# A change to a kernel

A Trainium2 kernel in raw Bass. Each change is traced through the code before it is run; then its result is given, and at the end why.

## The inputs

From the reference program:

~~~python
kernel_name = 'mk_flamingo_gated_d1_seqx_r8_808dc8'
~~~

The reference program's inputs, by name, type and shape:

~~~text
x: float32 [2, 512, 128]
ctx_1024: float32 [2, 32, 128]
g_xattn: float32 [1]
g_ffn: float32 [1]
L0_xattn_Wq: float32 [128, 128]
L0_xattn_bq: float32 [128]
L0_xattn_Wk: float32 [128, 128]
L0_xattn_bk: float32 [128]
L0_xattn_Wv: float32 [128, 128]
L0_xattn_bv: float32 [128]
L0_xattn_Wo: float32 [128, 128]
L0_ffn_Wg: float32 [8, 128]
L0_ffn_W1: float32 [8, 128, 512]
L0_ffn_b1: float32 [8, 512]
L0_ffn_W2: float32 [8, 512, 128]
L0_ffn_b2: float32 [8, 128]
~~~

## The kernel

This version passes the check below. Parts that the changes do not touch are left out, as marked.

~~~python
from contextlib import ExitStack
import concourse.bass as bass
from concourse import mybir
ALU = mybir.AluOpType
ACT = mybir.ActivationFunctionType
AX = mybir.AxisListType
F32 = mybir.dt.float32
F16 = mybir.dt.float16
I32 = mybir.dt.int32
U32 = mybir.dt.uint32
BF16 = mybir.dt.bfloat16
LN_EPS = 1e-5
K_SCALE = 16.0
P_LOG_SCALE = 5.545177444479562
O_SCALE = 16.0
WO_SCALE = 16.0
W_SCALE = 256.0
H_SCALE = 16.0
B2_SCALE = 256.0
def gated_block(nc, x, ctx_in, g_xattn, g_ffn, Wq, bq, Wk, bk, Wv, bv, Wo, Wg, W1, b1, W2, b2, out):
    B, N, D = x.shape
    M = ctx_in.shape[1]
    H = 16
    HD = D // H
    E, _, I = W1.shape
    P = 128
    T = N // P
    G = H * M // P
    HG = H // G
    C = I // P
    VC = HG * HD + HG
    BIAS_ROWS = 33
    MAX_ROWS = 32 + H
    K2 = 2
    SPARE = (B * N * K2 - E) // P
    NB = E + SPARE
    RING = 7
    CAP = B * N
    CHUNKS = CAP // P
    RW = D + 2
    ID_AT, GATE_AT = D, D + 1
    ON_DVE = (4, 5, 6, 7)
    ON_POOL = (0, 1, 2, 3)
    W1_HI, W1_LO, W2_HI, W2_LO, B2_AT, B1_AT = 0, I, 2 * I, 3 * I, 4 * I, 4 * I + D
    WR = B1_AT + 2 * C
    B2_ROWS = 33
    assert (B, N, D, M, E, I) == (2, 512, 128, 32, 8, 512)
    R_WG, R_B1, R_ALL = 0, E, E + E * C
    C_SMALL = 2 * D
    assert NB * P >= B * N * K2 and SPARE == 15 and CHUNKS == 8
    with ExitStack() as stack:
        def sb(name, shape, dt):
            return stack.enter_context(nc.sbuf_tensor(name, shape, dt))
        def sem(name):
            return stack.enter_context(nc.semaphore(name))
        bank = [stack.enter_context(nc.psum_tensor(f"bank{i}", [P, 512], F32)) for i in range(8)]
        ones = sb("ones", [P, P], F32)
        ident = sb("ident", [P, P], F32)
        ident_b = sb("ident_b", [P, P], BF16)
        ones33 = sb("ones33", [BIAS_ROWS, P], F16)
        head_mask = sb("head_mask", [P, H], F32)
        group_mask = sb("group_mask", [P, G, HG], F32)
        neg_sel = sb("neg_sel", [MAX_ROWS, G, HG, M], BF16)
        expert_no = sb("expert_no", [P, E], F32)
        ident_h = sb("ident_h", [P, P], F16)
        before = sb("before", [P, P], F16)
        ones_h = sb("ones_h", [P, P], F16)
        b2_rows = sb("b2_rows", [P, P], F16)
        fills = sb("fills", [1, E, CHUNKS - 1], F32)
        below = sb("below", [1, E, E], F32)
        spare_no = sb("spare_no", [1, SPARE, E - 1], F32)
        spare_next = sb("spare_next", [1, SPARE], F32)
        x_sb = sb("x_sb", [P, B, T, D], F32)
        ctx_sb = sb("ctx_sb", [B * M, D], F32)
        wk_sb = sb("wk_sb", [P, D], F32)
        wvo_sb = sb("wvo_sb", [P, 2, D], F32)
        wq_sb = sb("wq_sb", [P, D], F32)
        smalls = sb("smalls", [R_ALL, D], F32)
# ... lines 79 to 122 left out
        zT = k_bd[:, :, :, :].rearrange("p b h m -> p b (h m)")
        rows = sb("rows", [P, B, T, K2, RW], U32)
        rows_h, rows_f, rows_i = (rows[:, :, :, :, :].bitcast(dt) for dt in (F16, F32, I32))
        logits = sb("logits", [P, B, T, E], F32)
        top8 = sb("top8", [P, B, T, E], F32)
        top8_at = sb("top8_at", [P, B, T, E], U32)
        pick = sb("pick", [P, B, T, K2, E], F16)
        chosen = sb("chosen", [P, B, T + 1, E], F16)
        chosen_n = sb("chosen_n", [P, T // 2, E], F16)
        gap = sb("gap", [P, B, T], F32)
        th = sb("th", [P, B, T], F32)
        picked = sb("picked", [P, T, K2, E], F32)
        inside = sb("inside", [P, T, K2], F32)
        slot = sb("slot", [P, B, T, K2], U32)
        fuller = sb("fuller", [1, E, CHUNKS - 1], F32)
        spares = sb("spares", [1, E], F32)
# ... lines 139 to 159 left out
        h_hi, h_lo = h_hl[:, 0], h_hl[:, 1]
        taken = [p_hi[:, b].rearrange("p g n -> p (g n)").bitcast(F32).rearrange("p (k t d) -> p k t d", t=T, k=K2)
                 for b in range(B)]
        o_blk = raw2[:, :, :].rearrange("p e i -> p (e i)")[:, 0:NB * D].rearrange("p (n d) -> p n d", n=NB)
# ... lines 164 to 166 left out
        sent = nc.dram_tensor("sent", [E * CAP, RW], U32).ap()
        made = nc.dram_tensor("made", [K2 * CAP + 4 * P, D], F32).ap()
        ld_x = [sem(f"ld_x{b}") for b in range(B)]
        ld_ctx, ld_wk, ld_wvo, ld_small, ld_wq, ld_bk, ld_bq, ld_bv, ld_g, ld_b2 = (
            sem(n) for n in ("ld_ctx", "ld_wk", "ld_wvo", "ld_small", "ld_wq", "ld_bk", "ld_bq", "ld_bv", "ld_g",
                             "ld_b2"))
        ld_w = [sem(f"ld_w{e}") for e in range(E)]
        stored = sem("stored")
        pool_step, w_step, max_consts, neg_sel_done, group_mask_done, route_consts, b2_cleared = (
            sem(n) for n in ("pool_step", "w_step", "max_consts", "neg_sel_done", "group_mask_done", "route_consts",
                             "b2_cleared"))
        wkT_ps, ctxT_ps, bq33_ps, turned_ps, kT_ps, v_ps, g_ps = (
            sem(n) for n in ("wkT_ps", "ctxT_ps", "bq33_ps", "turned_ps", "kT_ps", "v_ps", "g_ps"))
        ident_done, head_mask_done, sel33_done, ones33_done, warm_done, cleared_early = (
            sem(n) for n in ("ident_done", "head_mask_done", "sel33_done", "ones33_done", "warm_done",
                             "cleared_early"))
        wkT_done, ctxT_done, ctxT4_done, bq33_done, turned_done, tanh_done = (
            sem(n) for n in ("wkT_done", "ctxT_done", "ctxT4_done", "bq33_done", "turned_done", "tanh_done"))
        kbd_done, kq_ps, bias_row_ps, bias_col_ps = (
            sem(n) for n in ("kbd_done", "kq_ps", "bias_row_ps", "bias_col_ps"))
        kq_hi_done, kq_lo_done, bias_hi_done, bias_lo_done, bias_col_done, v_done = (
            sem(n) for n in ("kq_hi_done", "kq_lo_done", "bias_hi_done", "bias_lo_done", "bias_col_done",
                             "v_done"))
        v32_done, v_step, sums_done = sem("v32_done"), sem("v_step"), sem("sums_done")
        wo32_done, wo_hi_done, wo_lo_done = sem("wo32_done"), sem("wo_hi_done"), sem("wo_lo_done")
        dve_step = sem("dve_step")
        xln_done, xT_ps, x_hi_done, x_lo_done = (sem(n) for n in ("xln_done", "xT_ps", "x_hi_done", "x_lo_done"))
        var_done, rstd_done = sem("var_done"), sem("rstd_done")
        scores_ps, max_done, max_split, maxT_ps, maxT_done = (
            sem(n) for n in ("scores_ps", "max_done", "max_split", "maxT_ps", "maxT_done"))
        scoresT_ps, exp_done, p_hi_done, p_hi_dve, p_lo_done = (
            sem(n) for n in ("scoresT_ps", "exp_done", "p_hi_done", "p_hi_dve", "p_lo_done"))
        pv_ps, o_done, oT_ps, o_hi_done, o_lo_done, attn_ps = (
            sem(n) for n in ("pv_ps", "o_done", "oT_ps", "o_hi_done", "o_lo_done", "attn_ps"))
        zln_done, zT_ps, zT_dve, zT_act, rows_done = (
            sem(n) for n in ("zln_done", "zT_ps", "zT_dve", "zT_act", "rows_done"))
        logits_ps, pick_done, counted, gap_done, th_done, rank_ps, slot_done, spare_done = (
            sem(n) for n in ("logits_ps", "pick_done", "counted", "gap_done", "th_done", "rank_ps", "slot_done", "spare_done"))
        b2_hi_done, b2_done, b1_done = sem("b2_hi_done"), sem("b2_done"), sem("b1_done")
        cleared, zeros_done, no_token, rows_twice, weighed = (
            sem(n) for n in ("cleared", "zeros_done", "no_token", "rows_twice", "weighed"))
        scattered = [sem(f"scattered{b}") for b in range(B)]
        z_got = [sem(f"z_got{m}") for m in range((NB + 1) // 2)]
        spare_loaded = [sem(f"spare_loaded{j}") for j in range(RING)]
        put = sem("put")
        back = [[sem(f"back{b}_{k}") for k in range(K2)] for b in range(B)]
        w_hi_act, w_split, w_split_dve = sem("w_hi_act"), sem("w_split"), sem("w_split_dve")
        turn_ps, turn_done, up_ps, gelu_done, hi_done, lo_done, down_ps, o_kept = (
            sem(n) for n in ("turn_ps", "turn_done", "up_ps", "gelu_done", "hi_done", "lo_done", "down_ps", "o_kept"))
        out_done = sem("out_done")
        tok = x.rearrange("b (p t) d -> p b t d", t=T)
        out_tok = out.rearrange("b (p t) d -> p b t d", t=T)
        wkT_bank = bank[3][:, 0:D]
        turned_bank = bank[5][:, 0:C_SMALL + R_ALL]
        ctxT_bank = bank[1][:, 0:B * M]
        bq33_bank = bank[6][:, 0:BIAS_ROWS]
        kT_bank = bank[2][:, 0:B * M]
        g_bank = bank[5][:, C_SMALL + R_ALL:C_SMALL + R_ALL + 2]
        bias_col_bank = [bank[5], bank[7]]
        v_bank = bank[0][:, 0:B * D].rearrange("p (b d) -> p b d", b=B)
        kq_bank = [bank[4], bank[7]]
        bias_row_bank = [bank[6], bank[1]]
        xT_bank = [bank[0], bank[1]]
        scores_bank = [bank[2], bank[3]]
        scoresT_bank = [bank[4], bank[5]]
        maxT_bank = [bank[5], bank[7]]
        half_bank = [bank[0], bank[1]]
        zT_bank = [[bank[2], bank[3]], half_bank]
        route_bank = bank[6]
        up_bank = [bank[2], bank[3], bank[7]]
        turn_bank = [bank[4], bank[0]]
        down_bank = [bank[5], bank[1]]
        TURNS = [tuple(range(j, min(j + 2, NB))) for j in range(0, NB, 2)]
        P_HI_DVE = [(0, 0), (0, 2)]
        HALVES = [slice(0, N // 2), slice(N // 2, N)]
        block = stack.enter_context(nc.Block())
        @block.sync
        def _(sp):
            sp.dma_start(wk_sb[:, :], Wk).then_inc(ld_wk, 16)
            sp.dma_start(x_sb[:, 0], tok[:, 0]).then_inc(ld_x[0], 16)
            sp.dma_start(qkv_rows[:, 1, :], bk.rearrange("(a d) -> a d", a=1)).then_inc(ld_bk, 16)
            sp.dma_start(wq_sb[:, :], Wq).then_inc(ld_wq, 16)
            sp.dma_start(qkv_rows[:, 0, :], bq.rearrange("(a d) -> a d", a=1)).then_inc(ld_bq, 16)
            sp.dma_start(x_sb[:, 1], tok[:, 1]).then_inc(ld_x[1], 16)
            sp.dma_start(wvo_sb[:, 0, :], Wv).then_inc(ld_wvo, 16)
            sp.dma_start(wvo_sb[:, 1, :], Wo).then_inc(ld_wvo, 16)
            sp.dma_start(smalls[R_WG:R_WG + E, :], Wg).then_inc(ld_small, 16)
            sp.dma_start(smalls[R_B1:R_B1 + E * C, :], b1.rearrange("e (c i) -> (e c) i", i=P)).then_inc(ld_small, 16)
            sp.dma_start(g_row[0:1, 0:1], g_xattn.rearrange("(a d) -> a d", a=1)).then_inc(ld_g, 16)
            sp.dma_start(g_row[0:1, 1:2], g_ffn.rearrange("(a d) -> a d", a=1)).then_inc(ld_g, 16)
            sp.dma_start(qkv_rows[:, 2, :], bv.rearrange("(a d) -> a d", a=1)).then_inc(ld_bv, 16)
            for e in range(E):
                sp.dma_start(raw1[:, e, :], W1[e]).then_inc(ld_w[e], 16)
                sp.dma_start(raw2[:, e, :].rearrange("p (c d) -> p c d", c=C),
                             W2[e].rearrange("(c p) d -> p c d", p=P)).then_inc(ld_w[e], 16)
            sp.wait_ge(b2_cleared, 1)
            for r in (0, 32):
                sp.dma_start(b2_sb[r:r + 1, :, :], b2.rearrange("(a e) d -> a e d", a=1)).then_inc(ld_b2, 16)
            sp.wait_ge(no_token, 1)
            sp.dma_start(sent.rearrange("(p j r) c -> p j (r c)", p=P, r=4),
                         z_rows[:, 0:4, :].rearrange("p r c -> p (r c)").unsqueeze(1).to_broadcast(
                             [P, E * CAP // (4 * P), 4 * RW])).then_inc(cleared, 16)
            def spare(j):
                sp.wait_ge(spare_done, 1)
                return sp.value_load(spare_v[0:1, j:j + 1], min_val=0, max_val=E * CHUNKS - 1)
            def load_spare(j, v):
                if j == 0:
                    sp.wait_ge(b2_done, 1)
                    sp.wait_ge(b1_done, 1)
                    sp.wait_ge(w_split, 2 * len(ON_POOL))
                    sp.wait_ge(w_split_dve, 2 * len(ON_DVE))
                if j >= RING:
                    sp.wait_ge(down_ps, E + j - RING + 1)
                sp.dma_start(spare_raw[:, (j % RING) * WR // 2:(j % RING + 1) * WR // 2],
                             wall[:, bass.ds((v // CHUNKS) * (WR // 2), WR // 2)]).then_inc(spare_loaded[j % RING], 16)
            def spare_rows(j, v):
                sp.dma_start(z_rows[:, E + j, :], sent[bass.ds(v * P, P), :]).then_inc(z_got[(E + j) // 2], 16)
            first = []
            for j in range(RING):
                first.append(spare(j))
                load_spare(j, first[j])
            for b in range(B):
                sp.wait_ge(scattered[b], 16 * T * K2)
            for j in range(RING):
                spare_rows(j, first[j])
            for j in range(RING, SPARE):
                v = spare(j)
                spare_rows(j, v)
                load_spare(j, v)
            sp.wait_ge(put, 16 * NB)
            for b in range(B):
                sp.dma_start(taken[b][:, 0], made[b * N:(b + 1) * N, :].rearrange("(p t) d -> p t d", t=T)
                             ).then_inc(back[b][0], 16)
            sp.wait_ge(out_done, 1)
            sp.dma_start(out_tok[:, 0], out_sb[:, 0]).then_inc(stored, 16)
            sp.wait_ge(out_done, 3)
            sp.dma_start(out_tok[:, 1, T // 2:T], out_sb[:, 1, T // 2:T]).then_inc(stored, 16)
            sp.wait_ge(stored, 16 * 3)
        @block.gpsimd
        def _(pool):
            gp = nc.gpsimd
            gp.memset(ones[:, :], 1.0).then_inc(pool_step, 1)
            pool.wait_ge(pool_step, 1)
            gp.affine_select(out=ident[:, :], in_=ones[:, :], pattern=[[-1, P]], compare_op=ALU.is_equal, fill=0.0,
                             base=0, channel_multiplier=1).then_inc(ident_done, 1)
            gp.memset(sel33[:, :], 0.0).then_inc(pool_step, 1)
            gp.memset(head_mask[:, :], K_SCALE * HD ** -0.5).then_inc(pool_step, 1)
            gp.memset(neg_half[:, :], -0.5).then_inc(pool_step, 1)
            pool.wait_ge(pool_step, 4)
            for r in (0, 32):
                gp.memset(sel33[:, r:r + 1], 1.0).then_inc(sel33_done, 1)
            gp.affine_select(out=head_mask[:, :], in_=head_mask[:, :], pattern=[[-HD, H]], compare_op=ALU.is_ge,
                             fill=0.0, base=0, channel_multiplier=1).then_inc(pool_step, 1)
            pool.wait_ge(pool_step, 5)
            gp.affine_select(out=head_mask[:, :], in_=head_mask[:, :], pattern=[[HD, H]], compare_op=ALU.is_ge,
                             fill=0.0, base=HD - 1, channel_multiplier=-1).then_inc(head_mask_done, 1)
            gp.memset(ones33[:, :], 1.0).then_inc(ones33_done, 1)
            gp.memset(group_mask[:, :, :], 1.0).then_inc(pool_step, 1)
            gp.affine_select(out=ident_b[:, :], in_=ones[:, :], pattern=[[-1, P]], compare_op=ALU.is_equal, fill=0.0,
                             base=0, channel_multiplier=1).then_inc(max_consts, 1)
            gp.memset(max_hl[:, :, :, :], 0.0).then_inc(max_consts, 1)
            def rstd_of(n):
                pool.wait_ge(var_done, n + 1)
                gp.tensor_tensor(rstd[:, n % B, :], var_eps[:, n % B, :], neg_half[:, :],
                                 ALU.pow).then_inc(rstd_done, 1)
# ... lines 332 to 348 left out
            rstd_of(1)
            gp.iota(rows_i[:, :, :, :, ID_AT], [[N, B], [1, T], [CAP, K2]], base=0, channel_multiplier=T,
                    allow_small_or_imprecise_dtypes=True).then_inc(route_consts, 1)
            pool.wait_ge(zeros_done, 1)
            gp.iota(z_i[:, 0:4, ID_AT], [[1, 4]], base=K2 * CAP, channel_multiplier=4,
                    allow_small_or_imprecise_dtypes=True).then_inc(no_token, 1)
            gp.iota(spare_no[:, :, :], [[1, SPARE], [0, E - 1]], base=0, channel_multiplier=0,
# ... lines 356 to 368 left out
                    allow_small_or_imprecise_dtypes=True).then_inc(route_consts, 1)
            gp.memset(below[:, :, :], 1.0).then_inc(pool_step, 1)
            gp.memset(b2_rows[:, :], 0.0).then_inc(pool_step, 1)
            gp.memset(wall_e[:, :, B2_AT:B2_AT + D], 0.0).then_inc(route_consts, 1)
            pool.wait_ge(pool_step, 11)
            pool.wait_ge(route_consts, 10)
            for r in (0, 32):
                gp.memset(b2_rows[r:r + 1, :], H_SCALE * W_SCALE / B2_SCALE).then_inc(route_consts, 1)
            pool.wait_ge(route_consts, 12)
            gp.affine_select(out=below[:, :, :], in_=below[:, :, :], pattern=[[1, E], [-1, E]],
                             compare_op=ALU.is_gt, fill=0.0, base=0, channel_multiplier=0).then_inc(route_consts, 1)
            def split_weights(e, *which):
                pool.wait_ge(ld_w[e], 32)
                for n in which or range(2):
                    raw, hi, lo = ((raw1, W1_HI, W1_LO), (raw2, W2_HI, W2_LO))[n]
                    pool.wait_ge(w_hi_act, 2 * e + n + 1)
                    gp.tensor_scalar(raw[:, e, :], raw[:, e, :], W_SCALE, 0.0, ALU.mult, ALU.add).then_inc(w_step, 1)
                    pool.wait_ge(w_step, 2 * e + n + 1)
                    gp.tensor_tensor(wall_e[:, e, lo:lo + I], raw[:, e, :], wall_e[:, e, hi:hi + I],
                                     ALU.subtract).then_inc(w_split, 1)
            heads = [P, B, H, HD]
            pool.wait_ge(group_mask_done, 1)
            pool.wait_ge(v32_done, 1)
            v_ = v32[:, :, :].rearrange("p b (h d) -> p b h d", h=H)
            gp.tensor_tensor(v_, v_, group_mask[:, :, :].rearrange("p g h -> p (g h)").unsqueeze(1).unsqueeze(3)
                             .to_broadcast(heads), ALU.mult).then_inc(v_step, 1)
            v_ = v32[:, :, :].rearrange("p b (g c) -> p (b g) c", g=G)
            v_hi = vr[:, :, :, 0:HG * HD].rearrange("p b g c -> p (b g) c")
            pool.wait_ge(v_step, 1)
            gp.tensor_tensor(v_hi, v_, unit[:, :].rearrange("p (u c) -> p u c", c=HG * HD),
                             ALU.mult).then_inc(v_step, 1)
            pool.wait_ge(v_step, 2)
            gp.tensor_tensor(v_lo[:, :, :, :].rearrange("p b g c -> p (b g) c"), v_, v_hi,
                             ALU.subtract).then_inc(v_done, 1)
            split_weights(0)
            split_weights(1)
            pool.wait_ge(p_lo_done, G)
            split_weights(2)
            split_weights(3)
            rstd_of(2)
            def scatter(b, *tiles):
                pool.wait_ge(cleared, 16)
                pool.wait_ge(rows_done, b + 1)
                pool.wait_ge(rows_twice, b + 1)
                pool.wait_ge(slot_done, b + 1)
                pool.wait_ge(weighed, b + 1)
                for t, k in tiles:
                    gp.indirect_dma_start(
                        sent, bass.IndirectOffsetOnAxis(ap=slot[:, b, t, k:k + 1], axis=0),
                        rows[:, b, t, k, :], None).then_inc(scattered[b], 16)
            places = [(t, k) for t in range(T) for k in range(K2)]
            scatter(0, *places[0:3])
            rstd_of(3)
            scatter(0, *places[3:])
            scatter(1, *places)
            for n in range(NB):
                pool.wait_ge(o_kept, n + 1)
                gp.indirect_dma_start(made, bass.IndirectOffsetOnAxis(ap=z_rows[:, n, ID_AT:ID_AT + 1], axis=0),
                                      o_blk[:, n, :], None).then_inc(put, 16)
        @block.scalar
        def _(act):
            ac = nc.scalar
            act.dma_start(ctx_sb[:, :], ctx_in.rearrange("b m d -> (b m) d")).then_inc(ld_ctx, 16)
            def halves_high(dst, b, ready, done):
                for half, cols in enumerate(HALVES):
                    high_half(dst[:, b, cols], half_bank[half][:, 0:N // 2], ready, 2 * b + half + 1, done)
            def high_half(dst, src, ready, value, done):
                act.wait_ge(ready, value)
                ac.copy(dst, src).then_inc(done, 1)
            def weights_high(e, *which):
                act.wait_ge(ld_w[e], 32)
                for n in which or range(2):
                    raw, hi = ((raw1, W1_HI), (raw2, W2_HI))[n]
                    ac.activation(wall_e[:, e, hi:hi + I], raw[:, e, :], ACT.Copy, scale=W_SCALE).then_inc(w_hi_act, 1)
            def kq_high(b):
                high_half(kq_hi[:, b, :], kq_bank[b][:, :], kq_ps, b + 1, kq_hi_done)
            def bias_high(b):
                high_half(bias33[:, b, :], bias_row_bank[b][0:BIAS_ROWS, :], bias_row_ps, b + 1, bias_hi_done)
            def bias_columns(b):
                act.wait_ge(bias_col_ps, b + 1)
                ac.activation(bias_col[:, b, :], bias_col_bank[b][:, 0:G], ACT.Copy, bias=P_LOG_SCALE,
                              scale=1.0 / K_SCALE).then_inc(bias_col_done, 1)
            def max_rows(b):
                act.wait_ge(maxT_ps, b + 1)
                ac.copy(maxT[:, b, :], maxT_bank[b][0:MAX_ROWS, 0:N // 2].bitcast(BF16)).then_inc(maxT_done, 1)
            def exponentials(b, g):
                act.wait_ge(scoresT_ps, b * G + g + 1)
                ac.activation(p32[:, b, g, :], scoresT_bank[g % 2][:, :], ACT.Exp, bias=bias_col[:, b, g:g + 1],
                              scale=1.0 / K_SCALE).then_inc(exp_done, 1)
            def p_high(b, g):
                act.wait_ge(exp_done, b * G + g + 1)
                ac.copy(p_hi[:, b, g, :], p32[:, b, g, :]).then_inc(p_hi_done, 1)
            def o_high(b):
                halves_high(o_hi, b, oT_ps, o_hi_done)
            def z_whole():
                for half, cols in enumerate(HALVES):
                    act.wait_ge(zT_ps, 2 + half + 1)
                    ac.copy(zT[:, 1, cols], zT_bank[1][half][:, 0:N // 2]).then_inc(zT_act, 1)
            def router_tanh(b):
                act.wait_ge(gap_done, b + 1)
                ac.activation(th[:, b, :], gap[:, b, :], ACT.Tanh, scale=0.5).then_inc(th_done, 1)
            def rows_again(b):
                act.wait_ge(rows_done, b + 1)
                ac.copy(rows_h[:, b, :, 1, 0:2 * D], rows_h[:, b, :, 0, 0:2 * D]).then_inc(rows_twice, 1)
            def keep_turned(m):
                if m == 0:
                    act.wait_ge(w_split, 2 * len(ON_POOL))
                    act.wait_ge(w_split_dve, 2 * len(ON_DVE))
                act.wait_ge(turn_ps, m + 1)
                n, k = TURNS[m][0], len(TURNS[m])
                ac.copy(zTb[:, n:n + k, :, :].rearrange("p n h t -> p (n h t)"),
                        turn_bank[m % 2][:, 0:k * P].bitcast(F16)).then_inc(turn_done, 1)
# ... lines 481 to 515 left out
            for b in range(B):
                s_ = ac.activation(vr[:, b, :, HG * HD:VC], group_mask[:, :, :], ACT.Copy, scale=1.0 / O_SCALE)
            s_.then_inc(sums_done, 1)
            weights_high(1)
            act.wait_ge(wo32_done, 1)
            ac.activation(wo_hi[:, :], wo32[:, :], ACT.Copy, scale=WO_SCALE).then_inc(wo_hi_done, 1)
            max_rows(0)
            act.wait_ge(bias_col_done, 1)
            exponentials(0, 0)
            exponentials(0, 1)
            p_high(0, 1)
            exponentials(0, 2)
            exponentials(0, 3)
            p_high(0, 3)
            weights_high(2)
            ac.copy(wall_e[:, :, B1_AT:B1_AT + 2 * C].bitcast(F32),
                    smallT[:, R_B1:R_B1 + E * C].rearrange("p (e c) -> p e c", e=E)).then_inc(b1_done, 1)
            for e in range(3, E):
                weights_high(e)
            bias_columns(1)
            o_high(0)
            max_rows(1)
            act.wait_ge(bias_col_done, 2)
            for g in range(G):
                exponentials(1, g)
                if g < 1:
                    p_high(1, g)
            for g in range(1, G):
                p_high(1, g)
            rows_again(0)
            router_tanh(0)
            o_high(1)
            act.wait_ge(ld_b2, 32)
            act.wait_ge(route_consts, 10)
            ac.activation(wall_e[0:B2_ROWS, :, B2_AT:B2_AT + D], b2_sb[:, :, :], ACT.Copy,
                          scale=B2_SCALE).then_inc(b2_hi_done, 1)
            z_whole()
            rows_again(1)
            router_tanh(1)
            ac.activation(gelu_first[:, :], ones[:, 0:1], ACT.Gelu)
            for b in range(B):
                act.wait_ge(scattered[b], 16 * T * K2)
            for m in range(E // 2):
                act.dma_start(z_rows[:, 2 * m:2 * m + 2, :],
                              sent.rearrange("(e r) c -> r e c", e=E)[0:P, 2 * m:2 * m + 2, :]).then_inc(z_got[m], 16)
            keep_turned(0)
            gelus(0)
            keep_turned(1)
            gelus(1)
            for n in range(2, NB):
                gelus(n)
                for m, blocks in enumerate(TURNS):
                    if m >= 2 and blocks[0] == n + 2:
                        keep_turned(m)
            act.wait_ge(put, 16 * NB)
            for b in range(B):
                act.dma_start(taken[b][:, 1], made[CAP + b * N:CAP + (b + 1) * N, :].rearrange(
                    "(p t) d -> p t d", t=T)).then_inc(back[b][1], 16)
            act.wait_ge(out_done, 2)
            act.dma_start(out_tok[:, 1, 0:T // 2], out_sb[:, 1, 0:T // 2]).then_inc(stored, 16)
        @block.tensor
        def _(pe):
            te = nc.tensor
            def product(out_, a_hi, a_lo, b_hi, b_lo, start=True, stop=True):
                te.matmul(out_, a_hi, b_hi, start=start, stop=False, skip_group_check=True)
                te.matmul(out_, a_hi, b_lo, start=False, stop=False, skip_group_check=True)
                return te.matmul(out_, a_lo, b_hi, start=False, stop=stop, skip_group_check=True)
            def transpose_x(b):
                pe.wait_ge(xln_done, 2 * (b + 1))
                if b:
                    pe.wait_ge(bias_lo_done, 2)
                for t in range(T):
                    t_ = te.transpose(xT_bank[b][:, t * P:(t + 1) * P], xln[:, b, t, :], ident[:, :])
                t_.then_inc(xT_ps, 1)
            def keys(b):
                pe.wait_ge(kbd_done, b + 1)
                te.matmul(kq_bank[b][:, :], wq_sb[:, :], k_bd[:, b].rearrange("p h m -> p (h m)"), start=True,
                          stop=True).then_inc(kq_ps, 1)
            def bias_row(b):
                te.matmul(bias_row_bank[b][0:BIAS_ROWS, :], bq33[:, :], k_bd[:, b].rearrange("p h m -> p (h m)"),
                          start=True, stop=True).then_inc(bias_row_ps, 1)
            def scores(b, *tiles):
                for t in tiles:
                    if t == 0:
                        pe.wait_ge(x_hi_done, b + 1)
# ... lines 601 to 604 left out
                    if n >= 2:
                        pe.wait_ge(max_done, n - 1)
                    rows = slice(t * P, (t + 1) * P)
                    product(scores_bank[n % 2][:, :], x_hi[:, b, rows], x_lo[:, b, rows], kq_hi[:, b, :],
                            kq_lo[:, b, :], stop=False)
                    if t == 0:
# ... lines 611 to 613 left out
            def bias_columns(b):
                pe.wait_ge(bias_lo_done, b + 1)
                for g in range(G):
                    t_ = te.matmul(bias_col_bank[b][:, g:g + 1], bias33[:, b, g * P:(g + 1) * P], ones33[:, 0:1],
                                   start=True, stop=True)
                t_.then_inc(bias_col_ps, 1)
            def transpose_max(b):
                pe.wait_ge(max_split, b + 1)
                pe.wait_ge(bias_col_done, b + 1)
                for t in range(T):
                    t_ = te.transpose(maxT_bank[b][0:MAX_ROWS, t * P // 2:(t + 1) * P // 2].bitcast(BF16),
                                      max_hl[:, b, t, :], ident_b[:, :])
                t_.then_inc(maxT_ps, 1)
            def begin_transposed(b, g):
                n = b * G + g
                if n >= 2:
                    pe.wait_ge(exp_done, n - 1)
                rows = slice(g * P, (g + 1) * P)
                product(scoresT_bank[n % 2][:, :], kq_hi[:, b, rows], kq_lo[:, b, rows], x_hi[:, b, :],
                        x_lo[:, b, :], stop=False)
            def less_maxima(b, g):
                pe.wait_ge(maxT_done, b + 1)
                pe.wait_ge(neg_sel_done, 1)
                te.matmul(scoresT_bank[(b * G + g) % 2][:, :], neg_sel[:, g].rearrange("p h m -> p (h m)"),
                          maxT[:, b, :], start=False, stop=True, skip_group_check=True).then_inc(scoresT_ps, 1)
            def scores_transposed(b, *groups):
                for g in groups:
                    begin_transposed(b, g)
                    less_maxima(b, g)
            def values(b):
                pe.wait_ge(p_hi_done, (b + 1) * G - len(P_HI_DVE))
                if b == 0:
                    pe.wait_ge(p_lo_done, G)
                else:
                    pe.wait_ge(p_lo_done, 2 * G)
                for half in range(2):
                    for u in range(2):
                        t = 2 * half + u
                        rows = slice(t * P, (t + 1) * P)
                        for g in range(G):
                            at = (u * G + g) * VC
                            first = u == 0 and g == 0
                            last = u == 1 and g == G - 1
                            full = half_bank[half][:, at:at + VC]
                            te.matmul(full, p_hi[:, b, g, rows], vr[:, b, g, :], start=first, stop=False,
                                      skip_group_check=True)
                            te.matmul(full[:, 0:HG * HD], p_hi[:, b, g, rows], v_lo[:, b, g, :], start=False,
                                      stop=False, skip_group_check=True)
                            t_ = te.matmul(full, p_lo[:, b, g, rows], vr[:, b, g, :], start=False, stop=last,
                                           skip_group_check=True)
                    t_.then_inc(pv_ps, 1)
            def transpose_halves(b, banks, src, ready, done):
                for half in range(2):
                    pe.wait_ge(ready, 2 * b + half + 1)
                    for u in range(2):
                        t_ = te.transpose(banks[half][:, u * P:(u + 1) * P], src[:, b, 2 * half + u, :],
                                          ident[:, :])
                    t_.then_inc(done, 1)
            def attention_out(b):
                for half in range(2):
                    pe.wait_ge(o_hi_done, 2 * b + half + 1)
                    pe.wait_ge(o_lo_done, 2 * b + half + 1)
                    for u in range(2):
                        rows = slice((2 * half + u) * P, (2 * half + u + 1) * P)
                        t_ = product(half_bank[half][:, u * P:(u + 1) * P], o_hi[:, b, rows], o_lo[:, b, rows],
                                     wo_hi[:, :], wo_lo[:, :], start=(u == 0), stop=(u == 1))
                    t_.then_inc(attn_ps, 1)
            def router(b):
                pe.wait_ge((zT_dve, zT_act)[b], 2)
                if b:
                    pe.wait_ge(slot_done, b)
                for t in range(T):
                    t_ = te.matmul(route_bank[:, (b * T + t) * E:(b * T + t + 1) * E], zT[:, b, t * P:(t + 1) * P],
                                   smallT[:, R_WG:R_WG + E], start=True, stop=True)
                t_.then_inc(logits_ps, 1)
            def ranks(b):
                pe.wait_ge(route_consts, 13)
                pe.wait_ge(pick_done, b + 1)
                at = B * T * E + b * (T + 1) * E
                rank = route_bank[:, at:at + (T + 1) * E]
                if b:
                    pe.wait_ge(counted, 1)
                    for u in range(T // 2):
                        te.matmul(rank, ones_h[:, :], chosen_n[:, u].unsqueeze(1).to_broadcast([P, T + 1, E]),
                                  start=(u == 0), stop=False, skip_group_check=True)
                te.matmul(rank, before[:, :], chosen[:, b].rearrange("p t e -> p (t e)"), start=(b == 0), stop=False,
                          skip_group_check=True)
                for by in range(1, T + 1):
                    t_ = te.matmul(rank[:, by * E:(T + 1) * E], ones_h[:, :],
                                   chosen[:, b, 0:T + 1 - by].rearrange("p t e -> p (t e)"), start=False,
                                   stop=(by == T), skip_group_check=True)
                t_.then_inc(rank_ps, 1)
            def turn(m):
                if m >= 2:
                    pe.wait_ge(turn_done, m - 1)
                elif m == 1:
                    pe.wait_ge(zT_act, 2)
                pe.wait_ge(z_got[m], 16 if TURNS[m][0] < E else 16 * len(TURNS[m]))
                for i, n in enumerate(TURNS[m]):
                    for h in range(2):
                        at = (2 * i + h) * P // 2
                        t_ = te.transpose(turn_bank[m % 2][:, at:at + P // 2].bitcast(F16),
                                          z_h[:, n, h * D:(h + 1) * D], ident_h[:, :])
                t_.then_inc(turn_ps, 1)
            def weights_of(n):
                return wall_e[:, n, :] if n < E else spare_w[:, (n - E) % RING, :]
            def up(n):
                pe.wait_ge(turn_done, n // 2 + 1)
                if n >= 3:
                    pe.wait_ge(gelu_done, C * (n - 2))
                if n >= E:
                    turn_no, at = divmod(n - E, RING)
                    pe.wait_ge(spare_loaded[at], 16 * (turn_no + 1))
                w = weights_of(n)
                for c in range(C):
                    cols = slice(c * P, (c + 1) * P)
                    t_ = product(up_bank[n % 3][:, cols], w[:, W1_HI + c * P:W1_HI + (c + 1) * P],
                                 w[:, W1_LO + c * P:W1_LO + (c + 1) * P], zTb[:, n, 0, :], zTb[:, n, 1, :])
                t_.then_inc(up_ps, 1)
            def down(n):
# ... lines 734 to 745 left out
                t_.then_inc(down_ps, 1)
            def stay_warm(n):
                for _ in range(n):
                    te.matmul(bank[7][:, :], warm[:, 0:P], warm[:, :], start=True, stop=True)
            pe.wait_ge(warm_done, 1)
            stay_warm(5)
            pe.wait_ge(ident_done, 1)
            pe.wait_ge(ld_wk, 16)
            te.transpose(wkT_bank, wk_sb[:, :], ident[:, :]).then_inc(wkT_ps, 1)
            pe.wait_ge(ld_ctx, 16)
            te.transpose(ctxT_bank, ctx_sb[:, :], ident[0:B * M, 0:B * M]).then_inc(ctxT_ps, 1)
            stay_warm(1)
            pe.wait_ge(wkT_done, 1)
            pe.wait_ge(ctxT_done, 1)
# ... lines 760 to 764 left out
            te.matmul(bq33_bank, qkv_rows[:, 0, :], sel33[:, :], start=True, stop=True).then_inc(bq33_ps, 1)
            stay_warm(2)
            pe.wait_ge(ld_wq, 16)
            keys(0)
            stay_warm(3)
            transpose_x(0)
            pe.wait_ge(bq33_done, 1)
# ... lines 772 to 785 left out
            pe.wait_ge(ctxT4_done, 1)
            pe.wait_ge(ld_bv, 16)
            for b in range(B):
                te.matmul(v_bank[:, b, :], ctxT4[:, b].rearrange("p h m -> p (h m)"), wvT, start=True, stop=False)
                t_ = te.matmul(v_bank[:, b, :], ones[0:1, :], qkv_rows[:, 2, :], start=False, stop=True)
            t_.then_inc(v_ps, 1)
            scores(0, 3)
            pe.wait_ge(ld_g, 32)
            te.matmul(g_bank, ones[0:1, :], g_row[:, :], start=True, stop=True).then_inc(g_ps, 1)
            pe.wait_ge(tanh_done, 1)
            bias_columns(0)
            transpose_x(1)
            pe.wait_ge(max_consts, 2)
            transpose_max(0)
            scores_transposed(0, 0)
            scores_transposed(0, 1, 2)
            scores(1, 0)
            scores_transposed(0, 3)
            scores(1, 1, 2)
            pe.wait_ge(v_done, 1)
            pe.wait_ge(sums_done, 1)
            values(0)
            bias_columns(1)
            scores(1, 3)
            transpose_halves(0, half_bank, o32, o_done, oT_ps)
            pe.wait_ge(wo_lo_done, 1)
            attention_out(0)
            begin_transposed(1, 0)
            transpose_max(1)
            begin_transposed(1, 1)
            for g in range(2):
                less_maxima(1, g)
            scores_transposed(1, 2, 3)
            pe.wait_ge(max_done, 2 * T)
            transpose_halves(0, zT_bank[0], zln, zln_done, zT_ps)
            router(0)
            values(1)
            ranks(0)
            transpose_halves(1, half_bank, o32, o_done, oT_ps)
            attention_out(1)
            transpose_halves(1, zT_bank[1], zln, zln_done, zT_ps)
            router(1)
            ranks(1)
            turn(0)
            up(0)
            turn(1)
            up(1)
            for n in range(NB):
                for m, blocks in enumerate(TURNS):
                    if m >= 2 and blocks[0] == n + 3:
                        turn(m)
                if n + 2 < NB:
                    up(n + 2)
                down(n)
        @block.vector
        def _(dve):
            ve = nc.vector
            count = [0]
            def link(ins):
                count[0] += 1
                ins.then_inc(dve_step, 1)
                dve.wait_ge(dve_step, count[0])
            def stats_of(src, b, *tiles):
                for t in tiles:
                    i_ = ve.bn_stats(stats[:, b, t, :], src[:, b, t, :])
                return i_
            def moments_of(b, last_stats):
                link(last_stats)
                for t in range(T):
                    i_ = ve.bn_aggr(moments[:, b, t, :], stats[:, b, t, :])
                link(i_)
                ve.tensor_scalar(var_eps[:, b, :], moments[:, b, :, 1], LN_EPS, None, ALU.add).then_inc(var_done, 1)
            def normalise(dst, src, b, value, done):
                dve.wait_ge(rstd_done, value)
                for t in range(T):
                    i_ = ve.tensor_scalar(dst[:, b, t, :], src[:, b, t, :], moments[:, b, t, 0:1],
                                          rstd[:, b, t:t + 1], ALU.subtract, ALU.mult)
                    if t % 2 == 1:
                        i_.then_inc(done, 1)
            def apart(b):
                ve.tensor_tensor(k_bd[:, b], kT_bank[:, b * M:(b + 1) * M].unsqueeze(1).to_broadcast([P, H, M]),
                                 head_mask[:, :].unsqueeze(2).to_broadcast([P, H, M]), ALU.mult).then_inc(kbd_done, 1)
            def low_half(dst, src, high, done, value):
                dve.wait_ge(done, value)
                return ve.tensor_tensor(dst, src, high, ALU.subtract)
            def x_low(b):
                low_half(x_lo[:, b, :], xT_bank[b][:, :], x_hi[:, b, :], x_hi_done, b + 1).then_inc(x_lo_done, 1)
            def keys_low(b):
                low_half(kq_lo[:, b, :], kq_bank[b][:, :], kq_hi[:, b, :], kq_hi_done, b + 1).then_inc(kq_lo_done, 1)
            def bias_low(b):
                low_half(bias33[32:33, b, :], bias_row_bank[b][32:33, :], bias33[32:33, b, :], bias_hi_done,
                         b + 1).then_inc(bias_lo_done, 1)
            def maxima(b, *tiles):
                for t in tiles:
                    n = b * T + t
                    dve.wait_ge(scores_ps, n + 1)
                    ve.tensor_reduce(maxes[:, b, t, :], scores_bank[n % 2][:, :].rearrange("p (h m) -> p h m", h=H),
                                     AX.X, ALU.max).then_inc(max_done, 1)
            def split_maxima(b):
                dve.wait_ge(max_done, T * (b + 1))
                link(ve.tensor_copy(max_hl[:, b, :, 0:H], maxes[:, b, :, :]))
                ve.tensor_tensor(max_hl[:, b, :, 32:32 + H], maxes[:, b, :, :], max_hl[:, b, :, 0:H],
                                 ALU.subtract).then_inc(max_split, 1)
            def wo_low():
                dve.wait_ge(wo_hi_done, 1)
                ve.scalar_tensor_tensor(out=wo_lo[:, :], in0=wo32[:, :], scalar=WO_SCALE, in1=wo_hi[:, :],
                                        op0=ALU.mult, op1=ALU.subtract).then_inc(wo_lo_done, 1)
            def b2_low():
                dve.wait_ge(b2_hi_done, 1)
                at = wall_e[32:33, :, B2_AT:B2_AT + D]
                ve.scalar_tensor_tensor(out=at, in0=b2_sb[32:33, :, :], scalar=B2_SCALE, in1=at, op0=ALU.mult,
                                        op1=ALU.subtract).then_inc(b2_done, 1)
            def gate_constants():
                dve.wait_ge(tanh_done, 1)
                ve.tensor_scalar(half_gate[:, 0:1], tanh_g[:, 1:2], 0.5 / (H_SCALE * W_SCALE), None, ALU.mult)
                link(ve.tensor_scalar(half_gate[:, 1:2], tanh_g[:, 1:2], -0.5 / (H_SCALE * W_SCALE), None, ALU.mult))
            def p_low(b, g):
                if (b, g) in P_HI_DVE:
                    dve.wait_ge(exp_done, b * G + g + 1)
                    ve.tensor_copy(p_hi[:, b, g, :], p32[:, b, g, :]).then_inc(p_hi_dve, 1)
                    dve.wait_ge(p_hi_dve, P_HI_DVE.index((b, g)) + 1)
                else:
                    dve.wait_ge(p_hi_done, b * G + g + 1 - sum(at < (b, g) for at in P_HI_DVE))
                ve.tensor_tensor(p_lo[:, b, g, :], p32[:, b, g, :], p_hi[:, b, g, :],
                                 ALU.subtract).then_inc(p_lo_done, 1)
            def normalise_heads(b, half):
                dve.wait_ge(pv_ps, 2 * b + half + 1)
                sums = half_bank[half][:, 0:2 * G * VC].rearrange("p (u c) -> p u c", c=VC)
                r_ = r_den[:, b, 2 * half:2 * half + 2].rearrange("p t g h -> p (t g) h")
                link(ve.reciprocal(r_, sums[:, :, HG * HD:VC]))
                ve.tensor_tensor(
                    o32[:, b, 2 * half:2 * half + 2, :].rearrange("p t (g h d) -> p (t g) h d", g=G, h=HG),
                    sums[:, :, 0:HG * HD].rearrange("p u (h d) -> p u h d", h=HG),
                    r_.unsqueeze(3).to_broadcast([P, 2 * G, HG, HD]), ALU.mult).then_inc(o_done, 1)
            def halves_low(dst, high, b, high_done, done):
                for half, cols in enumerate(HALVES):
                    low_half(dst[:, b, cols], half_bank[half][:, 0:N // 2], high[:, b, cols], high_done,
                             2 * b + half + 1).then_inc(done, 1)
            def o_low(b):
                halves_low(o_lo, o_hi, b, o_hi_done, o_lo_done)
            def residual(b):
                for half in range(2):
                    tiles = slice(2 * half, 2 * half + 2)
                    dve.wait_ge(attn_ps, 2 * b + half + 1)
                    link(ve.scalar_tensor_tensor(
                        out=x1[:, b, tiles].rearrange("p t d -> p (t d)"), in0=half_bank[half][:, 0:N // 2],
                        scalar=1.0 / (O_SCALE * WO_SCALE), in1=x_sb[:, b, tiles].rearrange("p t d -> p (t d)"),
                        op0=ALU.mult, op1=ALU.add))
                    i_ = stats_of(x1, b, 2 * half, 2 * half + 1)
                moments_of(b, i_)
            def z_whole():
                for half, cols in enumerate(HALVES):
                    dve.wait_ge(zT_ps, half + 1)
                    ve.tensor_copy(zT[:, 0, cols], zT_bank[0][half][:, 0:N // 2]).then_inc(zT_dve, 1)
            def split_rows(b):
                dve.wait_ge(zln_done, 2 * (b + 1))
                link(ve.tensor_copy(rows_h[:, b, :, 0, 0:D], zln[:, b]))
                ve.tensor_tensor(rows_h[:, b, :, 0, D:2 * D], zln[:, b], rows_h[:, b, :, 0, 0:D],
                                 ALU.subtract).then_inc(rows_done, 1)
            def read_logits(b):
                dve.wait_ge(route_consts, 13)
                dve.wait_ge(logits_ps, b + 1)
                at = b * T * E
                link(ve.tensor_copy(logits[:, b].rearrange("p t e -> p (t e)"), route_bank[:, at:at + T * E]))
                for t in range(T):
                    i_ = ve.max(top8[:, b, t, :], logits[:, b, t, :])
                link(i_)
            def choose(b):
                for t in range(T):
                    i_ = ve.max_index(top8_at[:, b, t, :], top8[:, b, t, :], logits[:, b, t, :])
                link(i_)
                wide = [P, T, K2, E]
                link(ve.tensor_tensor(pick[:, b], expert_no[:, :].unsqueeze(1).unsqueeze(1).to_broadcast(wide),
                                      top8_at[:, b, :, 0:K2].unsqueeze(3).to_broadcast(wide), ALU.is_equal))
                ve.tensor_tensor(chosen[:, b, 0:T], pick[:, b, :, 0], pick[:, b, :, 1],
                                 ALU.add).then_inc(pick_done, 1)
                ve.tensor_tensor(gap[:, b, :], top8[:, b, :, 0], top8[:, b, :, 1], ALU.subtract).then_inc(gap_done, 1)
            def count_chosen():
                dve.wait_ge(pick_done, 1)
                ve.tensor_tensor(chosen_n[:, :, :], chosen[:, 0, 0:T // 2], chosen[:, 0, T // 2:T],
                                 ALU.add).then_inc(counted, 1)
            def locate(b):
# ... lines 968 to 971 left out
                link(ve.tensor_tensor(picked[:, :, :, :], pick[:, b],
                                      rank.unsqueeze(2).to_broadcast([P, T, K2, E]), ALU.mult))
                link(ve.tensor_reduce(inside[:, :, :], picked[:, :, :, :], AX.X, ALU.add))
                ve.scalar_tensor_tensor(out=slot[:, b], in0=top8_at[:, b, :, 0:K2], scalar=float(CAP),
                                        in1=inside[:, :, :], op0=ALU.mult, op1=ALU.add).then_inc(slot_done, 1)
            def weigh(b):
                dve.wait_ge(th_done, b + 1)
                ve.tensor_scalar(rows_f[:, b, :, 0, GATE_AT], th[:, b, :], 1.0, half_gate[:, 0:1], ALU.add, ALU.mult)
                ve.tensor_scalar(rows_f[:, b, :, 1, GATE_AT], th[:, b, :], -1.0, half_gate[:, 1:2], ALU.add,
                                 ALU.mult).then_inc(weighed, 1)
            def list_spares():
# ... lines 983 to 995 left out
                link(ve.tensor_tensor(spare_chunk[:, :], spare_next[:, :], spare_base[:, :], ALU.subtract))
                link(ve.tensor_scalar(spare_chunk[:, :], spare_chunk[:, :], CHUNKS - 1.0, None, ALU.min))
                ve.scalar_tensor_tensor(out=spare_v[:, :], in0=spare_expert[:, :], scalar=float(CHUNKS),
                                        in1=spare_chunk[:, :], op0=ALU.mult, op1=ALU.add).then_inc(spare_done, 1)
            def split_weights(e, *which):
                for n in which:
                    raw, hi, lo = ((raw1, W1_HI, W1_LO), (raw2, W2_HI, W2_LO))[n]
                    dve.wait_ge(w_hi_act, 2 * e + n + 1)
                    ve.scalar_tensor_tensor(out=wall_e[:, e, lo:lo + I], in0=raw[:, e, :], scalar=W_SCALE,
                                            in1=wall_e[:, e, hi:hi + I], op0=ALU.mult,
                                            op1=ALU.subtract).then_inc(w_split_dve, 1)
            def split_hidden(n):
                dve.wait_ge(gelu_done, C * (n + 1))
                if n >= 3:
                    dve.wait_ge(down_ps, n - 2)
                k = n % 3
                ve.tensor_scalar(h_hi[:, k, :, :], h32[k][:, :, :], H_SCALE, None, ALU.mult).then_inc(hi_done, 1)
                dve.wait_ge(hi_done, n + 1)
                ve.scalar_tensor_tensor(out=h_lo[:, k, :, :], in0=h32[k][:, :, :], scalar=H_SCALE,
                                        in1=h_hi[:, k, :, :], op0=ALU.mult, op1=ALU.subtract).then_inc(lo_done, 1)
            def keep_out(n):
                dve.wait_ge(down_ps, n + 1)
                if n == 0:
                    dve.wait_ge(w_split, 2 * len(ON_POOL))
                    dve.wait_ge(w_split_dve, 2 * len(ON_DVE))
                ve.tensor_scalar(o_blk[:, n, :], down_bank[n % 2][:, 0:D], z_f[:, n, GATE_AT:GATE_AT + 1], None,
                                 ALU.mult).then_inc(o_kept, 1)
            def finish(b, *parts):
                dve.wait_ge(back[b][0], 16)
                link(ve.tensor_tensor(half_y[b], taken[b][:, 0].rearrange("p t d -> p (t d)"),
                                      x1[:, b].rearrange("p t d -> p (t d)"), ALU.add))
                dve.wait_ge(back[b][1], 16)
                for t0, t1 in parts:
                    ve.tensor_tensor(out_sb[:, b, t0:t1].rearrange("p t d -> p (t d)"),
                                     taken[b][:, 1, t0:t1].rearrange("p t d -> p (t d)"),
                                     half_y[b][:, t0 * D:t1 * D], ALU.add).then_inc(out_done, 1)
# ... lines 1032 to 1111 left out
INS = ["x", "ctx_1024", "g_xattn", "g_ffn", "L0_xattn_Wq", "L0_xattn_bq", "L0_xattn_Wk", "L0_xattn_bk", "L0_xattn_Wv",
       "L0_xattn_bv", "L0_xattn_Wo", "L0_ffn_Wg", "L0_ffn_W1", "L0_ffn_b1", "L0_ffn_W2", "L0_ffn_b2"]
def kernel(**inputs):
# ... lines 1115 to 1119 left out
    for name in INS:
        a = np.ascontiguousarray(inputs[name])
        arrays[name] = a
        args.append(nc.dram_tensor(name, a.shape, mybir.dt.from_np(a.dtype), kind="ExternalInput").ap())
    out = nc.dram_tensor("out", arrays["x"].shape, F32, kind="ExternalOutput").ap()
# ... lines 1125 to 1128 left out
~~~

## The check

Each version is built for the chip and then run in the instruction-level simulator with its race detector on. The run must end, and the outputs must be finite and agree with the reference within bounds. A version can fail by a data race, a semaphore race, a deadlock, NaN or inf, wrong values, a read of memory that it has not written, or a refusal by the build. The simulator fills memory that was never written with NaN and refuses most reads of bytes that still belong to an earlier tile.

## Change 1, to the kernel above

~~~diff
--- before.py
+++ after.py
@@ -823,9 +823,15 @@
             ranks(0)
             transpose_halves(1, half_bank, o32, o_done, oT_ps)
             attention_out(1)
+            stay_warm(6)
             transpose_halves(1, zT_bank[1], zln, zln_done, zT_ps)
             router(1)
+            stay_warm(4)
             ranks(1)
+            for n in range(T * K2):
+                pe.wait_ge(scattered[0], 16 * T * K2)
+                pe.wait_ge(scattered[1], 16 * (n + 1))
+                stay_warm(4)
             turn(0)
             up(0)
             turn(1)
~~~

### Trace

1. Hunks, all in the tensor block:
 - `stay_warm(6)` after `attention_out(1)`: six matmuls reading `warm`, writing `bank[7]`.
 - `stay_warm(4)` between `router(1)` and `ranks(1)`: same operands.
 - A loop of `T * K2` = 4·2 = 8 trips before `turn(0)`: it waits on `scattered[0]` at 128, then on `scattered[1]` at 16·(n+1), then issues four more matmuls into `bank[7]`.

2. Bank 7: is a reader still there when the new writes land? Its users are `kq_bank[1]`, `bias_col_bank[1]`, `maxT_bank[1]` and `up_bank[2]`. The batch 1 bias columns are read by ScalarE, and `transpose_max(1)` opens with `pe.wait_ge(bias_col_done, b + 1)`, so 2. The transposed maxima are read by `max_rows(1)`, which raises `maxT_done` to 2, and `less_maxima(1, 0)` waits for 2. Both waits precede `attention_out(1)` on the tensor queue. `transpose_max(1)` itself overwrote the bank, so the key product was needed no longer. `up(2)` follows on the same queue, and its `product` begins with `start=True`. The bank is free for all 6 + 4 + 32 matmuls.

3. Does an open accumulation group suffer? Between `router(1)` and `ranks(1)` the live data is in `route_bank`, bank 6. Per the Trainium skill's PSUM page, a first matmul clears written bits only over the bank it writes, so bank 6 is untouched. `transpose_halves(1, zT_bank[1], ...)` uses banks 0 and 1.

4. Is `warm` still intact? Its declaration and fill are in left-out lines; the only printed facts are the `warm_done` wait before `stay_warm(5)` and its use as both matmul operands. Whether its bytes are shared with a later buffer is not shown. This stays an unknown and is not counted as a fault.

5. Can the new waits block for ever? `scattered[1]` needs `slot_done` = 2, hence `rank_ps` = 2, which `ranks(1)` signals before the loop. `rows_twice`, `weighed` and `cleared` come from ScalarE, VectorE and the sync queue. `rows_done` and `logits_ps` precede too. The sync queue waits for `down_ps` only at j >= 7, after its own scatter waits. GpSimd waits on `o_kept` only after all scatters are issued. The totals are 8·16 = 128 on each semaphore, and the last trip asks for 16·8 = 128. No cycle.

6. What meets each partial wait? The producer is:
 `for t, k in tiles:` `gp.indirect_dma_start(...)` with `.then_inc(scattered[b], 16)`.
 `scatter(1, *places)` issues eight DMAs with no wait between them, all on `scattered[1]`.
 Trip n = 0 waits for 16, n = 3 for 64, n = 7 for 128.

7. Does queue order make 16 mean "the first scatter is done"? The Trainium skill's DMA page says each of 16 engines posts its own +1 when its share lands, that engines finish independently, and that two DMAs in flight sharing one semaphore let the later one's early increments fill the earlier one's count. So 16 may be 12 from scatter 0 and 4 from scatter 1. At n = 3, 64 may likewise include increments from scatters 4 to 7. Only 128 identifies a unique set. Trips 0 to 6 are thus waits that different increments can meet.

8. Do existing waits on several in-flight DMAs also use partial counts? `put` is waited at `16 * NB`, `stored` at 48, `ld_w[e]` at 32, `ld_g` at 32, `scattered[b]` at `16 * T * K2`: each is the full total. `spare_loaded[at]` uses 16·(turn_no+1), but a reload is issued only after `pe` has signalled `down_ps` for the former occupant, so the increments are ordered. The new loop has no such ordering: nothing between scatters waits for PE.

9. Does it matter that the loop only warms the array? Values are unaffected: no buffer consumed by PE depends on the partial count, and `turn(0)` still waits on `z_got[0]`. The ambiguity is in the semaphore use itself, which the check judges separately. `scattered[0]` at 128 is a full total and is sound.

10. Weighing: bank 7, the accumulation groups and progress close. The unseen home of `warm` is the lesser risk. The partial waits on `scattered[1]` remain open on every schedule, because eight unordered DMAs feed one semaphore. The forecast is a semaphore race at the first trips of the new loop, with correct numbers otherwise.

Verdict before the run: it fails with a semaphore race (chance of passing: 25 in 100).

### Result

The version failed with a semaphore race.

~~~text
SemaphoreRace: PE (I-1497) waits for semaphore $208 scattered1 >= 16, which can be met by Pool (I-644) (incremented it to 16) and also by Pool (I-665) (incremented it to 128): on hardware the wait may pass after either.
~~~

## Trying a fix

Steps 6 and 7 found this fault. Trip n = 0 makes PE (I-1497) wait for `scattered1` >= 16, and Pool's (I-644) and (I-665), which reaches 128, can both meet it. A repair needs waits on ordered or complete counts; two existing semaphores give these without new ones.

~~~diff
--- before.py
+++ after.py
@@ -831,5 +831,7 @@
             for n in range(T * K2):
                 pe.wait_ge(scattered[0], 16 * T * K2)
-                pe.wait_ge(scattered[1], 16 * (n + 1))
+                pe.wait_ge(slot_done, B)
+                if n + 1 == T * K2:
+                    pe.wait_ge(scattered[1], 16 * T * K2)
                 stay_warm(4)
             turn(0)
~~~

`slot_done` reaches 2 through one ordered VectorE increment per batch, and `ranks(1)` supplies its input before the loop. `scattered[1]` is now awaited only at its total of 128, so no subset of scatters can meet a wait. All matmuls stay, with the last four after the scatters. The remaining risk is that `warm` may share bytes with a later buffer, since its declaration is left out. Chance of passing: 79 in 100.

The patched version passed the check.

The pass confirms that full counts close the race and, with all 42 added matmuls kept, that `warm` and `bank[7]` raise no error in the simulator; the patched version was not run on a chip. For the check, the patch cures the fault. It gives up the pacing by single scatters: 28 of the loop's 32 matmuls may now run before any batch 1 scatter lands. The wait on `slot_done` was not tested alone.

## Why change 1 failed

The ground of the deciding rule stands in the Trainium skill's DMA page: DMAs in flight that share a semaphore can fill each other's count. Where nothing orders their increments, a partial count is ambiguous, and only their full total is definite. Before the change, every printed wait on `scattered[b]` asked for `16 * T * K2`, which is 128.

On a chip. Only the checker objects to this; by the code and the pages no harm to the result on a chip follows (not run).

On a chip. Only the checker objects to this; by the code and the pages no harm to the result on a chip follows (not run).

The trace in hindsight. The forecast was right. Steps 6 and 7 decided it, tying partial thresholds to eight unordered DMAs on one semaphore. Recounted: 4·2 = 8 trips, thresholds 16 to 128, and 6 + 4 + 32 = 42 added matmuls hold. Step 4 rested on left-out lines for where `warm` lives. The failing version's numerical results are not shown.

To carry over. When a wait is added on a semaphore that several in-flight DMAs increment, check that every increment which the threshold does not count is ordered after the wait, or after the increments that it does count. Where neither holds, wait for the full total, use a separate semaphore, or wait on some other ordered event, even where the wait only paces filler work.
